# Weight inspection moved to ScalarE and spread through attention and the output projection, with a new staging tile for the FFN output rows

A Trainium2 kernel in Tile, reviewed for correctness before it was run.

## The reference

~~~python
import numpy as np
import jax
import jax.numpy as jnp
def _softmax(x, axis=-1):
    return jax.nn.softmax(x, axis=axis)
def _gelu(x):
    return jax.nn.gelu(x, approximate=True)
def _silu(x):
    return jax.nn.silu(x)
def _sigmoid(x):
    return jax.nn.sigmoid(x)
def _layernorm(x, axis=-1, eps=1e-05):
    m = jnp.mean(x, axis=axis, keepdims=True)
    v = jnp.var(x, axis=axis, keepdims=True)
    return (x - m) / jnp.sqrt(v + eps)
def _scatter_add(tgt, idx, src, axis=0):
    return tgt.at[idx].add(src)
def _segment_sum(src, seg, n):
    return jax.ops.segment_sum(src, seg, n)
kernel_name = 'mk_gnn_ffn_d1_gnn_r8_61fc6c'
def setup_inputs(seed: int=0):
    np.random.seed(seed)
    _w = jnp.asarray
    def _rec_inputs():
        import jax
        import jax.numpy as jnp
        _gk = jax.random.key(seed)
        x = -0.0005963 + 1.001 * jax.random.normal(jax.random.fold_in(_gk, 1), (384, 1024), jnp.float32)
        src = jax.random.randint(jax.random.fold_in(_gk, 2), (12288,), 0, 384, jnp.int32)
        dst = jnp.minimum((384 * jax.random.uniform(jax.random.fold_in(_gk, 3), (12288,)) ** 2.0).astype(jnp.int32), 3071)
        _o = jnp.argsort(dst, stable=True)
        src = src[_o]
        dst = dst[_o]
        edge_type_5 = jax.random.randint(jax.random.fold_in(_gk, 12), (12288,), 0, 5, jnp.int32)
        return (x, src, dst, edge_type_5)
    x, src, dst, edge_type_5 = _rec_inputs()
    def _L0_gnn_setup():
        import jax, jax.numpy as jnp
        import numpy as np
        N = 384
        E = 12288
        IN_F = 1024
        OUT_F = 1024
        H = 16
        D = OUT_F // H
        NUM_ETYPES = 4
        def _build_mask(edge_index, edge_type, edge_type_weights, dtype):
            src, dst = (edge_index[0], edge_index[1])
            w = jax.nn.softplus(edge_type_weights)
            mask = jnp.full((N, N), -jnp.inf, dtype=dtype)
            mask = mask.at[src, dst].set(w[edge_type - 1])
            diag = jnp.diagonal(mask)
            idx = jnp.arange(N)
            mask = mask.at[idx, idx].set(jnp.where(jnp.isneginf(diag), w[3], diag))
            return mask
        key = jax.random.key(seed)
        ks = jax.random.split(key, 20)
        p = lambda k, shape: jax.random.normal(k, shape, dtype=jnp.float32) * 0.02
        return {'x': jax.random.normal(ks[0], (N, IN_F), dtype=jnp.float32), 'edge_index': jax.random.randint(ks[1], (2, E), 0, N), 'edge_type': jax.random.randint(ks[2], (E,), 1, NUM_ETYPES + 1), 'edge_type_weights': jnp.ones((NUM_ETYPES,), jnp.float32) + 0.1 * jax.random.normal(ks[3], (NUM_ETYPES,), dtype=jnp.float32), 'wq': p(ks[4], (OUT_F, IN_F)), 'bq': p(ks[5], (OUT_F,)), 'wk': p(ks[6], (OUT_F, IN_F)), 'bk': p(ks[7], (OUT_F,)), 'wv': p(ks[8], (OUT_F, IN_F)), 'bv': p(ks[9], (OUT_F,)), 'wiq': p(ks[10], (OUT_F, OUT_F)), 'biq': p(ks[11], (OUT_F,)), 'wik': p(ks[12], (OUT_F, OUT_F)), 'bik': p(ks[13], (OUT_F,)), 'wiv': p(ks[14], (OUT_F, OUT_F)), 'biv': p(ks[15], (OUT_F,)), 'wo': p(ks[16], (OUT_F, OUT_F)), 'bo': p(ks[17], (OUT_F,))}
    _L0_gnn_all = _L0_gnn_setup()
    _L0_gnn_in = {k: v for k, v in _L0_gnn_all.items() if k in ('edge_type_weights', 'wq', 'bq', 'wk', 'bk', 'wv', 'bv', 'wiq', 'biq', 'wik', 'bik', 'wiv', 'biv', 'wo', 'bo')}
    del _L0_gnn_all
    def _L0_ffn_setup():
        import jax, jax.numpy as jnp
        import numpy as np
        D_IN, D_HID = (1024, 512)
        def _ternary(key, shape):
            return jax.random.randint(key, shape, -1, 2).astype(jnp.float32)
        def _tlin(x, w, s):
            return jnp.einsum('bsi,oi->bso', x, w) * s
        key = jax.random.key(seed)
        ks = jax.random.split(key, 12)
        inv = lambda fan: 1.0 / np.sqrt(fan).astype(np.float32)
        return {'x': jax.random.normal(ks[0], (4, 256, D_IN), dtype=jnp.float32), 'w1_w': _ternary(ks[1], (D_HID, D_IN)), 'w1_s': jax.random.uniform(ks[2], (D_HID,), dtype=jnp.float32) * inv(D_IN), 'w2_w': _ternary(ks[3], (D_HID, D_IN)), 'w2_s': jax.random.uniform(ks[4], (D_HID,), dtype=jnp.float32) * inv(D_IN), 'h1_w': _ternary(ks[5], (D_HID, D_HID)), 'h1_s': jax.random.uniform(ks[6], (D_HID,), dtype=jnp.float32) * inv(D_HID), 'h2_w': _ternary(ks[7], (D_HID, D_HID)), 'h2_s': jax.random.uniform(ks[8], (D_HID,), dtype=jnp.float32) * inv(D_HID), 'w3_w': _ternary(ks[9], (D_IN, D_HID)), 'w3_s': jax.random.uniform(ks[10], (D_IN,), dtype=jnp.float32) * inv(D_HID)}
    _L0_ffn_all = _L0_ffn_setup()
    _L0_ffn_in = {k: v for k, v in _L0_ffn_all.items() if k in ('w1_w', 'w1_s', 'w2_w', 'w2_s', 'h1_w', 'h1_s', 'h2_w', 'h2_s', 'w3_w', 'w3_s')}
    del _L0_ffn_all
    return {'x': x, 'src': src, 'dst': dst, 'edge_type_5': edge_type_5, 'L0_gnn_edge_type_weights': _L0_gnn_in['edge_type_weights'], 'L0_gnn_wq': _L0_gnn_in['wq'], 'L0_gnn_bq': _L0_gnn_in['bq'], 'L0_gnn_wk': _L0_gnn_in['wk'], 'L0_gnn_bk': _L0_gnn_in['bk'], 'L0_gnn_wv': _L0_gnn_in['wv'], 'L0_gnn_bv': _L0_gnn_in['bv'], 'L0_gnn_wiq': _L0_gnn_in['wiq'], 'L0_gnn_biq': _L0_gnn_in['biq'], 'L0_gnn_wik': _L0_gnn_in['wik'], 'L0_gnn_bik': _L0_gnn_in['bik'], 'L0_gnn_wiv': _L0_gnn_in['wiv'], 'L0_gnn_biv': _L0_gnn_in['biv'], 'L0_gnn_wo': _L0_gnn_in['wo'], 'L0_gnn_bo': _L0_gnn_in['bo'], 'L0_ffn_w1_w': _L0_ffn_in['w1_w'], 'L0_ffn_w1_s': _L0_ffn_in['w1_s'], 'L0_ffn_w2_w': _L0_ffn_in['w2_w'], 'L0_ffn_w2_s': _L0_ffn_in['w2_s'], 'L0_ffn_h1_w': _L0_ffn_in['h1_w'], 'L0_ffn_h1_s': _L0_ffn_in['h1_s'], 'L0_ffn_h2_w': _L0_ffn_in['h2_w'], 'L0_ffn_h2_s': _L0_ffn_in['h2_s'], 'L0_ffn_w3_w': _L0_ffn_in['w3_w'], 'L0_ffn_w3_s': _L0_ffn_in['w3_s']}
def reference(x, src, dst, edge_type_5, L0_gnn_edge_type_weights, L0_gnn_wq, L0_gnn_bq, L0_gnn_wk, L0_gnn_bk, L0_gnn_wv, L0_gnn_bv, L0_gnn_wiq, L0_gnn_biq, L0_gnn_wik, L0_gnn_bik, L0_gnn_wiv, L0_gnn_biv, L0_gnn_wo, L0_gnn_bo, L0_ffn_w1_w, L0_ffn_w1_s, L0_ffn_w2_w, L0_ffn_w2_s, L0_ffn_h1_w, L0_ffn_h1_s, L0_ffn_h2_w, L0_ffn_h2_s, L0_ffn_w3_w, L0_ffn_w3_s):
    import jax
    import jax.numpy as jnp
    def _L0_gnn_ref(x, edge_index, edge_type, edge_type_weights, wq, bq, wk, bk, wv, bv, wiq, biq, wik, bik, wiv, biv, wo, bo):
        import jax, jax.numpy as jnp
        import numpy as np
        N = 384
        E = 12288
        IN_F = 1024
        OUT_F = 1024
        H = 16
        D = OUT_F // H
        NUM_ETYPES = 4
        def _build_mask(edge_index, edge_type, edge_type_weights, dtype):
            src, dst = (edge_index[0], edge_index[1])
            w = jax.nn.softplus(edge_type_weights)
            mask = jnp.full((N, N), -jnp.inf, dtype=dtype)
            mask = mask.at[src, dst].set(w[edge_type - 1])
            diag = jnp.diagonal(mask)
            idx = jnp.arange(N)
            mask = mask.at[idx, idx].set(jnp.where(jnp.isneginf(diag), w[3], diag))
            return mask
        q = x @ wq.T + bq
        k = x @ wk.T + bk
        v = x @ wv.T + bv
        q2 = (q @ wiq.T + biq).reshape(N, H, D).transpose(1, 0, 2)
        k2 = (k @ wik.T + bik).reshape(N, H, D).transpose(1, 0, 2)
        v2 = (v @ wiv.T + biv).reshape(N, H, D).transpose(1, 0, 2)
        mask = _build_mask(edge_index, edge_type, edge_type_weights, x.dtype)
        scale = 1.0 / np.sqrt(D).astype(np.float32)
        scores = jnp.einsum('hnd,hmd->hnm', q2, k2) * scale + mask[None]
        attn = jax.nn.softmax(scores, axis=-1)
        out = jnp.einsum('hnm,hmd->hnd', attn, v2)
        out = out.transpose(1, 0, 2).reshape(N, OUT_F)
        return out @ wo.T + bo
    def _L0_ffn_ref(x, w1_w, w1_s, w2_w, w2_s, h1_w, h1_s, h2_w, h2_s, w3_w, w3_s):
        import jax, jax.numpy as jnp
        import numpy as np
        D_IN, D_HID = (1024, 512)
        def _ternary(key, shape):
            return jax.random.randint(key, shape, -1, 2).astype(jnp.float32)
        def _tlin(x, w, s):
            return jnp.einsum('bsi,oi->bso', x, w) * s
        h = jax.nn.silu(_tlin(x, w1_w, w1_s)) * _tlin(x, w2_w, w2_s)
        h = jax.nn.gelu(_tlin(h, h1_w, h1_s), approximate=False)
        h = jax.nn.gelu(_tlin(h, h2_w, h2_s), approximate=False)
        return _tlin(h, w3_w, w3_s)
    edge_index = jnp.stack([src, dst])
    x = x + _L0_gnn_ref(_layernorm(x, axis=-1), edge_index, edge_type_5, L0_gnn_edge_type_weights, L0_gnn_wq, L0_gnn_bq, L0_gnn_wk, L0_gnn_bk, L0_gnn_wv, L0_gnn_bv, L0_gnn_wiq, L0_gnn_biq, L0_gnn_wik, L0_gnn_bik, L0_gnn_wiv, L0_gnn_biv, L0_gnn_wo, L0_gnn_bo)
    x = x + _L0_ffn_ref(_layernorm(x, axis=-1)[None], L0_ffn_w1_w, L0_ffn_w1_s, L0_ffn_w2_w, L0_ffn_w2_s, L0_ffn_h1_w, L0_ffn_h1_s, L0_ffn_h2_w, L0_ffn_h2_s, L0_ffn_w3_w, L0_ffn_w3_s)[0]
    return x
_drawn_inputs = setup_inputs
def setup_inputs(seed=0):
    import zlib
    import numpy as np
    out = dict(_drawn_inputs(seed))
    spreads = {}
    factors = {}
    for name, (base, spread) in spreads.items():
        noise = np.random.default_rng([zlib.crc32(name.encode()), seed]).standard_normal(out[name].shape)
        drawn = base * np.exp(spread * noise) if base else spread * noise
        out[name] = jnp.asarray(drawn.astype(out[name].dtype))
    for name, factor in factors.items():
        out[name] = (out[name] * factor).astype(out[name].dtype)
    return out
~~~

## The kernel before

This version passed the check below.

~~~python
from contextlib import ExitStack
import concourse.bass as bass
import concourse.tile as tile
from concourse import mybir
from concourse.masks import make_identity
from concourse._compat import with_exitstack
FP = mybir.dt.float32
FR = mybir.dt.float32r
BF = mybir.dt.bfloat16
HF = mybir.dt.float16
I32 = mybir.dt.int32
AF = mybir.ActivationFunctionType
ALU = mybir.AluOpType
N = 384
F = 1024
FH = 512
E = 12288
H = 16
D = 64
P = 128
NT = N // P
KF = F // P
KH = FH // P
NCOL = E // P
DEEP = 2
AHEAD = 3
CHUNK = 8
CELLS = N * N
EPS = 1e-5
FAR = 1e30
BQ, BK, BV, BIQ, BIK, W1S, W2S, H1S, H2S = 0, 8, 16, 24, 32, 40, 44, 48, 52
NVEC = 56
@with_exitstack
def gnn_ffn_kernel(ctx: ExitStack, tc: tile.TileContext, x, edges, etw, vecs, rows,
                   wq, wiq, wk, wik, wv, wiv, wo, w1, w2, h1, h2, w3, out):
    nc = tc.nc
    const = ctx.enter_context(tc.tile_pool(name="const", bufs=1))
    wpool = ctx.enter_context(tc.tile_pool(name="weights", bufs=4))
    act = ctx.enter_context(tc.tile_pool(name="act", bufs=1))
    stage = ctx.enter_context(tc.tile_pool(name="stage", bufs=2))
    small = ctx.enter_context(tc.tile_pool(name="small", bufs=4))
    ps_mm = ctx.enter_context(tc.tile_pool(name="ps_mm", bufs=2, space=bass.MemoryType.PSUM))
    engines = mybir.EngineType
    order = ctx.enter_context(ExitStack())
    order.enter_context(tc.manual_schedule(
        engines={engines.SP, engines.Activation, engines.DVE, engines.PE}))
    xs = act.tile([P, NT, F], FP, name="xs")
    for queue, c in ((nc.sync, slice(0, FH)), (nc.scalar, slice(FH, F))):
        queue.dma_start(xs[:, 0, c], x[:P, c])
    for t in (1, 2):
        nc.sync.dma_start(xs[:, t, :], x[t * P:(t + 1) * P, :])
    ed = const.tile([P, 3, NCOL], I32, name="ed")
    nc.scalar.dma_start(ed, edges)
    wt = const.tile([P, 4], FP, name="wt")
    vec = const.tile([P, NVEC], FP, name="vec")
    row = const.tile([P, 3, F], FP, name="row")
    def load_small():
        nc.sync.dma_start(vec, vecs)
        nc.sync.dma_start(wt, bass.AP(tensor=etw.tensor, offset=etw.offset, ap=[[0, P], [1, 4]]))
    def load_rows():
        nc.sync.dma_start(row, bass.AP(tensor=rows.tensor, offset=rows.offset,
                                       ap=[[0, P], [F, 3], [1, F]]))
    def load_w(name, parts, rounded=False, between=None):
        w = wpool.tile([P, 8 * FH], FR if rounded else FP, tag="w", name=name)
        views, at = [], 0
        for src, c0, c1 in parts:
            k, n = src.shape[0] // P, c1 - c0
            v = w[:, at:at + k * n].rearrange("p (k n) -> p k n", k=k)
            queue = nc.gpsimd if rounded else nc.sync
            cuts = (0, n // 2, n) if between else (0, n)
            for a, b in zip(cuts, cuts[1:]):
                tc.keep_in_program_order(queue.dma_start(
                    v[:, :, a:b], src[:, c0 + a:c0 + b].rearrange("(k p) n -> p k n", p=P)))
                if a == 0 and between:
                    between()
            views.append(v)
            at += k * n
        return views
    ident = const.tile([P, P], FP, name="ident")
    make_identity(nc, ident)
    eps = const.tile([P, 1], FP, name="eps")
    nc.vector.memset(eps, EPS)
    ones = const.tile([P, 1], FP, name="ones")
    nc.vector.memset(ones, 1.0)
    negw = const.tile([P, 4], FP, name="negw")
    biqs = const.tile([P, KF], FP, name="biqs")
    nmask = const.tile([P, NT, N], FP, name="nmask")
    def statistics(t, st, i):
        nc.vector.bn_stats(st[:, i, :], xs[:, t, i * FH:(i + 1) * FH])
    def moments(t, st=None):
        if st is None:
            st = small.tile([P, 2, 6], FP, name="st")
            for i in range(2):
                statistics(t, st, i)
        mv = small.tile([P, 2], FP, name="mv")
        nc.vector.bn_aggr(mv, st.rearrange("p a b -> p (a b)"))
        sd = small.tile([P, 1], FP, name="sd")
        nc.scalar.activation(sd, mv[:, 1:2], AF.Sqrt, bias=eps, scale=1.0)
        rs = small.tile([P, 1], FP, name="rs")
        nc.vector.reciprocal(rs, sd)
        mr = small.tile([P, 1], FP, name="mr")
        nc.vector.scalar_tensor_tensor(mr, mv[:, 0:1], -1.0, rs, op0=ALU.mult, op1=ALU.mult)
        return mv, rs, mr
    def layernorm(t, xn, st=None):
        mv, rs, mr = moments(t, st)
        nc.vector.tensor_scalar(xn[:, :FH], xs[:, t, :FH], mv[:, 0:1], rs,
                                op0=ALU.subtract, op1=ALU.mult)
        nc.scalar.activation(xn[:, FH:], xs[:, t, FH:], AF.Identity, bias=mr, scale=rs)
    def matmul_T(w, src, o):
        nk = w.shape[1]
        ps = ps_mm.tile([P, 512], FP, tag="mm", name="ps")
        for k in range(nk):
            nc.tensor.matmul(ps[:, :N], lhsT=w[:, k, o * P:(o + 1) * P], rhs=src[:, k, :],
                             start=(k == 0), stop=(k == nk - 1))
        return ps[:, :N]
    def matmul_R(w, src, t):
        nk = w.shape[1]
        ps = ps_mm.tile([P, 512], FP, tag="mm", name="ps")
        for k in range(nk):
            nc.tensor.matmul(ps[:, :w.shape[2]], lhsT=src[:, k, t * P:(t + 1) * P], rhs=w[:, k, :],
                             start=(k == 0), stop=(k == nk - 1))
        return ps[:, :w.shape[2]]
    halves = lambda name, w: [(f"{name}{i}", [(w, i * FH, (i + 1) * FH)]) for i in range(2)]
    plan = (halves("wq", wq) + halves("wiq", wiq) + halves("wv", wv) + halves("wiv", wiv)
            + halves("wk", wk) + halves("wik", wik) + halves("wo", wo))
    ffn = [("w1", [(w1, 0, FH)]), ("w2", [(w2, 0, FH)]),
           ("h12", [(h1, 0, FH), (h2, 0, FH)]), ("w3", [(w3, 0, F)])]
    early = []
    queue = []
    def prefetch(between=None):
        if plan:
            queue.append(load_w(*plan.pop(0), between=between))
    prefetch(load_small)
    bits = const.tile([P, FH], I32, name="bits")
    pieces = [(w, i) for w in (w1, w2, h1, h2, w3)
              for i in range(w.shape[0] * w.shape[1] // (P * F))]
    def inspect(raws):
        for raw in raws:
            w, i = pieces.pop(0)
            nc.sync.dma_start(raw, bass.AP(tensor=w.tensor, offset=w.offset + i * P * F,
                                           ap=[[F, P], [1, F]]))
            for h in range(2):
                nc.vector.tensor_tensor(bits, bits, raw[:, h * FH:(h + 1) * FH].bitcast(I32),
                                        op=ALU.bitwise_or)
    q2T = act.tile([P, KF, N], FP, name="q2T")
    k2T = act.tile([P, KF, N], FP, name="k2T")
    v2 = act.tile([P, NT, F], FP, name="v2")
    xT = act.tile([P, KF, N], FP, tag="xT", name="xT")
    with tc.tile_pool(name="edge", bufs=1) as ep, tc.tile_pool(name="krow", bufs=2) as krp, \
            tc.tile_pool(name="table", bufs=1, space=bass.MemoryType.DRAM) as dram:
        tab = dram.tile([CELLS + DEEP * P, 1], FP, name="tab")
        keyd = dram.tile([NCOL, P], FP, name="keyd")
        nc.gpsimd.memset(nmask, 0.0)
        for t in range(NT):
            nc.gpsimd.affine_select(nmask[:, t, :], nmask[:, t, :], pattern=[[1, N]], base=-t * P,
                                    channel_multiplier=-1, compare_op=ALU.not_equal, fill=1.0)
        jp = ep.tile([P, DEEP * P], I32, name="jp")
        nc.gpsimd.iota(jp, pattern=[[1, DEEP * P]], base=0, channel_multiplier=-1)
        spare = ep.tile([P, CHUNK], FP, name="spare")
        nc.gpsimd.iota(spare, pattern=[[0, CHUNK // DEEP], [P, DEEP]], base=CELLS,
                       channel_multiplier=1, allow_small_or_imprecise_dtypes=True)
        later = ep.tile([P, DEEP * P], FP, name="later")
        bare = ep.tile([P, NT, N], FP, name="bare")
        edf = ep.tile([P, 2, NCOL], FP, name="edf")
        key = ep.tile([P, NCOL], FP, name="key")
        keyr = ep.tile([NCOL, P], FP, name="keyr")
        sp = ep.tile([P, 4, 4], FP, name="sp")
        sts = [small.tile([P, 2, 6], FP, name="st") for _ in range(NT)]
        mvs, sds, rss, mrs, xn = {}, {}, {}, {}, {}
        wide, narrow = slice(0, FH), slice(FH, F)
        def warm(n):
            pt = ps_up.tile([P, 4, P], FP, tag="up", name="pw")
            for i in range(n):
                nc.tensor.transpose(pt[:, i % 4, :], ident, ident)
        def deviation(t):
            mvs[t] = small.tile([P, 2], FP, name="mv")
            nc.vector.bn_aggr(mvs[t], sts[t].rearrange("p a b -> p (a b)"))
            sds[t] = small.tile([P, 1], FP, name="sd")
            nc.scalar.activation(sds[t], mvs[t][:, 1:2], AF.Sqrt, bias=eps, scale=1.0)
        def scales(t):
            rss[t] = small.tile([P, 1], FP, name="rs")
            nc.vector.reciprocal(rss[t], sds[t])
            mrs[t] = small.tile([P, 1], FP, name="mr")
            nc.vector.scalar_tensor_tensor(mrs[t], mvs[t][:, 0:1], -1.0, rss[t],
                                           op0=ALU.mult, op1=ALU.mult)
            xn[t] = stage.tile([P, F], FP, tag="stage", name="xn")
        def normal(t):
            nc.vector.tensor_scalar(xn[t][:, wide], xs[:, t, wide], mvs[t][:, 0:1], rss[t],
                                    op0=ALU.subtract, op1=ALU.mult)
            nc.scalar.activation(xn[t][:, narrow], xs[:, t, narrow], AF.Identity, bias=mrs[t],
                                 scale=rss[t])
        pts = {}
        def turned(t):
            for g in range(2):
                pts[t, g] = ps_up.tile([P, 4, P], FP, tag="up", name="pt")
                for i in range(4):
                    k = 4 * g + i
                    nc.tensor.transpose(pts[t, g][:, i, :], xn[t][:, k * P:(k + 1) * P], ident)
        def evicted(t, g, copy):
            copy(xT[:, 4 * g:4 * g + 4, t * P:(t + 1) * P], pts.pop((t, g)))
        with tc.tile_pool(name="ps_up", bufs=5, space=bass.MemoryType.PSUM) as ps_up:
            warm(24)
            statistics(0, sts[0], 0)
            statistics(0, sts[0], 1)
            deviation(0)
            statistics(1, sts[1], 0)
            scales(0)
            normal(0)
            turned(0)
            warm(10)
            statistics(1, sts[1], 1)
            deviation(1)
            evicted(0, 0, nc.scalar.copy)
            statistics(2, sts[2], 0)
            scales(1)
            normal(1)
            evicted(0, 1, nc.scalar.copy)
            turned(1)
            statistics(2, sts[2], 1)
            deviation(2)
            nc.vector.tensor_copy(edf, ed[:, 0:2, :])
            scales(2)
            normal(2)
            evicted(1, 0, nc.scalar.copy)
            nc.vector.scalar_tensor_tensor(key, edf[:, 0, :], float(N), edf[:, 1, :],
                                           op0=ALU.mult, op1=ALU.add)
            turned(2)
            kt = ps_mm.tile([P, 512], FP, tag="mm", name="kt")
            nc.tensor.transpose(kt[:NCOL, :P], key, ident)
            evicted(1, 1, nc.scalar.copy)
            evicted(2, 0, nc.vector.tensor_copy)
            evicted(2, 1, nc.scalar.copy)
            nc.vector.tensor_copy(keyr, kt[:NCOL, :P])
            nc.sync.dma_start(keyd, keyr)
        nc.vector.scalar_tensor_tensor(sp[:, 0, :], wt, -1.0, wt, op0=ALU.mult, op1=ALU.max)
        nc.scalar.activation(sp[:, 1, :], sp[:, 0, :], AF.Exp, scale=-1.0)
        nc.scalar.activation(sp[:, 2, :], sp[:, 1, :], AF.Ln, bias=1.0, scale=1.0)
        nc.vector.tensor_scalar(later, jp, 0.0, None, op0=ALU.is_gt)
        nc.vector.tensor_scalar(bare, nmask, 0.0, FAR, op0=ALU.is_equal, op1=ALU.mult)
        nc.vector.scalar_tensor_tensor(sp[:, 3, :], wt, 0.0, sp[:, 2, :], op0=ALU.max, op1=ALU.add)
        nc.vector.tensor_scalar(negw, sp[:, 3, :], -1.0, None, op0=ALU.mult)
        nc.vector.scalar_tensor_tensor(bare, nmask, negw[:, 3:4], bare, op0=ALU.mult, op1=ALU.add)
        cells = tab[:CELLS, 0].rearrange("(t p m) -> p t m", t=NT, p=P)
        cnt = ep.tile([P, NCOL], FP, name="cnt")
        cell = ep.tile([P, NCOL], I32, name="cell")
        val = ep.tile([P, NCOL], FP, name="val")
        def values():
            ty = ep.tile([P, NCOL], I32, name="ty")
            nc.vector.tensor_scalar(ty, ed[:, 2, :], 3.0, None, op0=ALU.add)
            ty3 = ep.tile([P, NCOL], I32, name="ty3")
            nc.vector.tensor_single_scalar(ty3, ty, 3, op=ALU.bitwise_and)
            for j in range(4):
                vj = ep.tile([P, NCOL], FP, tag="vj", name="vj")
                nc.vector.tensor_scalar(vj if j else val, ty3, float(j), negw[:, j:j + 1],
                                        op0=ALU.is_equal, op1=ALU.mult)
                if j:
                    nc.vector.tensor_add(val, val, vj)
        def keys(c0):
            n = min(CHUNK + DEEP - 1, NCOL - c0)
            kr = krp.tile([P, CHUNK + DEEP - 1, P], FP, tag="kr", name="kr")
            src = keyd[c0:c0 + n, :]
            nc.sync.dma_start(kr[:, :n, :], bass.AP(tensor=src.tensor, offset=src.offset,
                                                    ap=[[0, P], [P, n], [1, P]]))
            return kr.rearrange("p c j -> p (c j)")
        def targets(c0, krf):
            for j in range(CHUNK):
                c = c0 + j
                w = min(DEEP, NCOL - c) * P
                jk = krp.tile([P, DEEP * P], BF, tag="jk", name="jk")
                nc.vector.scalar_tensor_tensor(jk[:, :w], krf[:, j * P:j * P + w], key[:, c:c + 1],
                                               later[:, :w], op0=ALU.is_equal, op1=ALU.mult,
                                               accum_out=cnt[:, c:c + 1])
            s = slice(c0, c0 + CHUNK)
            lost = krp.tile([P, CHUNK], FP, tag="lost", name="lost")
            nc.vector.scalar_tensor_tensor(lost, cnt[:, s], 0.0, spare, op0=ALU.is_gt, op1=ALU.mult)
            nc.vector.tensor_tensor(cell[:, s], key[:, s], lost, op=ALU.max)
        sent = []
        def after(ins, earlier):
            tc.add_manual_dep(ins, earlier.name, mybir.DependencyInfo(
                mybir.DependencyClass.Sync, mybir.DependencyReason.DATA), reason="table")
        def scatter(c0):
            for c in range(c0, c0 + CHUNK):
                i = nc.gpsimd.indirect_dma_start(
                    out=tab, in_=val[:, c:c + 1], in_offset=None,
                    out_offset=bass.IndirectOffsetOnAxis(ap=cell[:, c:c + 1], axis=0)).ins
                for other in sent[-DEEP + 1:]:
                    tc.declare_no_dep(i, other, reason="no cell in common")
                if len(sent) >= DEEP:
                    after(i, sent[-DEEP])
                sent.append(i)
        nc.vector.tensor_scalar(biqs, vec[:, BIQ:BIQ + KF], -0.125, None, op0=ALU.mult)
        for c0 in range(0, NCOL, CHUNK):
            kr = keys(c0)
            if c0 == 0:
                nc.sync.dma_start(cells, bare)
                prefetch()
            targets(c0, kr)
            if c0 == 0:
                values()
            scatter(c0)
            if c0 in (2 * CHUNK, 5 * CHUNK):
                prefetch()
        load_rows()
        nc.vector.memset(bits, 0)
        read = nc.gpsimd.dma_start(nmask, cells).ins
        for i in sent[-DEEP:]:
            after(read, i)
        def project(src, name, bias, dst=None, scale=1.0):
            if dst is None:
                dst = act.tile([P, KF, N], FP, tag="t", name=name, bufs=2)
            for half in range(2):
                (w,) = queue.pop(0)
                for i in range(4):
                    o = 4 * half + i
                    ps = matmul_T(w, src, i)
                    nc.scalar.activation(dst[:, o, :], ps, AF.Identity, bias=bias[:, o:o + 1],
                                         scale=scale)
                prefetch()
            return dst
        qT = project(xT, "qT", vec[:, BQ:])
        project(qT, "q2T", biqs, dst=q2T, scale=-0.125)
        vT = project(xT, "vT", vec[:, BV:])
        for half in range(2):
            (w,) = queue.pop(0)
            c = slice(half * FH, (half + 1) * FH)
            for t in range(NT):
                ps = matmul_R(w, vT, t)
                nc.vector.tensor_add(v2[:, t, c], ps, row[:, 0, c])
            prefetch()
        for t in range(NT):
            tc.keep_in_program_order(
                nc.gpsimd.tensor_add(xs[:, t, :], xs[:, t, :], row[:, 1, :]))
        inspect([stage.tile([P, F], FP, tag="stage", name="raw") for _ in range(8)])
        kT = project(xT, "kT", vec[:, BK:])
    wik = [queue.pop(0)[0] for _ in range(2)]
    wos = [queue.pop(0)[0] for _ in range(2)]
    aT = act.tile([P, KF, N], FP, tag="xT", name="aT")
    ps_ff = ctx.enter_context(tc.tile_pool(name="ps_ff", bufs=4, space=bass.MemoryType.PSUM))
    def bank(name="ps"):
        return ps_ff.tile([P, 512], FP, tag="ff", name=name)
    def out_steps(ps, t, half, k0, k1):
        for k in range(k0, k1):
            nc.tensor.matmul(ps, lhsT=aT[:, k, t * P:(t + 1) * P], rhs=wos[half][:, k, :],
                             start=k == 0, stop=k == KF - 1)
        return k1
    def inspect_more(trio, n=0):
        if trio:
            raw = act.tile([P, NT, F], FP, tag="t", name="raw", bufs=2)
            inspect([raw[:, i, :] for i in range(NT)])
        inspect([stage.tile([P, F], FP, tag="stage", name="raw") for _ in range(n)])
    with tc.tile_pool(name="attn", bufs=1) as ap, \
            tc.tile_pool(name="ps_pt", bufs=2, space=bass.MemoryType.PSUM) as ps_pt:
        pTs = [act.tile([P, KF, N], FP, tag="t", name="pTa", bufs=2),
               ap.tile([P, 2 * NT, N], FP, name="pTb")]
        es, dens = {}, {}
        def project_k2():
            for o in range(KF):
                ps = ps_mm.tile([P, 512], FP, tag="mm", name="ps")
                for k in range(KF):
                    nc.tensor.matmul(ps[:, :N], lhsT=wik[o // 4][:, k, o % 4 * P:(o % 4 + 1) * P],
                                     rhs=kT[:, k, :], start=(k == 0), stop=(k == KF - 1))
                    if k == KF - 1:
                        nc.scalar.activation(k2T[:, o, :], ps[:, :N], AF.Identity,
                                             bias=vec[:, BIK + o:BIK + o + 1])
                        if o % 4 == 3:
                            early.append(load_w(*ffn[o // 4], rounded=True))
                    yield
        def scores(u):
            pair, t = divmod(u, NT)
            out = []
            for j in range(2):
                sc = bank("sc")
                r = slice(j * D, (j + 1) * D)
                nc.tensor.matmul(sc[:, :N], lhsT=q2T[r, pair, t * P:(t + 1) * P],
                                 rhs=k2T[r, pair, :], start=True, stop=True)
                out.append(sc)
            return out
        def exponentials(u, scs):
            t = u % NT
            es[u] = []
            dens[u] = small.tile([P, 2], FP, name="den")
            for j, sc in enumerate(scs):
                e = ap.tile([P, N], FP, tag="e", name="e", bufs=9)
                lo = small.tile([P, 1], FP, name="lo")
                nc.vector.tensor_tensor_reduce(e, sc[:, :N], nmask[:, t, :], 1.0, 3e38,
                                               op0=ALU.add, op1=ALU.min, accum_out=lo)
                nc.scalar.activation(e, e, AF.Exp, bias=lo, scale=-1.0,
                                     accum_out=dens[u][:, j:j + 1])
                es[u].append(e)
        def normalised(u):
            rd = small.tile([P, 2], FP, name="rd")
            nc.vector.reciprocal(rd, dens.pop(u))
            for j, e in enumerate(es[u]):
                nc.vector.tensor_scalar(e, e, rd[:, j:j + 1], None, op0=ALU.mult)
        def transposed(u):
            pair, t = divmod(u, NT)
            out = []
            for j, e in enumerate(es.pop(u)):
                pt = ps_pt.tile([P, NT, P], FP, tag="pt", name="pp")
                for m in range(NT):
                    nc.tensor.transpose(pt[:, m, :], e[:, m * P:(m + 1) * P], ident)
                out.append((pTs[pair % 2][:, j * NT:(j + 1) * NT, t * P:(t + 1) * P], pt))
            return out
        def weighted(pair):
            av = ps_mm.tile([P, 512], FP, tag="mm", name="av")
            for m in range(NT):
                for j in range(2):
                    h = 2 * pair + j
                    nc.tensor.matmul(av[j * D:(j + 1) * D, :N], lhsT=v2[:, m, h * D:(h + 1) * D],
                                     rhs=pTs[pair % 2][:, j * NT + m, :],
                                     start=(m == 0), stop=(m == NT - 1))
            nc.scalar.copy(aT[:, pair, :], av[:, :N])
        units = H // 2 * NT
        slots = [[0], *([u, u + 1] for u in range(1, units - 1, 2)), [units - 1]]
        loaded = small.tile([P, 1], FP, name="loaded")
        nc.scalar.activation(loaded, eps, AF.Exp)
        k2 = project_k2()
        done, pairs, left = 0, 0, (KF - AHEAD) * KF
        for _ in range(AHEAD * KF):
            next(k2)
        begun = []
        for s, new in enumerate(slots):
            old = slots[s - 1] if s else []
            scs = [scores(u) for u in new]
            for u, sc in zip(new, scs):
                exponentials(u, sc)
            if s >= 2 and max(slots[s - 2]) >= NT * pairs + NT - 1:
                weighted(pairs)
                pairs += 1
            for i in range(2):
                if i < len(old):
                    pt = transposed(old[i])
                    nc.vector.tensor_copy(*pt[0])
                    nc.scalar.copy(*pt[1])
                if i < len(new):
                    normalised(new[i])
                if i == 0:
                    share = min(7 + -(-(left - 7) * s // (len(slots) - 3)), left) - done
                    for _ in range(share):
                        next(k2)
                    done += share
                    if s >= len(slots) - 2:
                        if not begun:
                            begun.append((bank(), 0))
                        ps, k = begun.pop()
                        begun.append((ps, out_steps(ps, 0, 0, k, k + 3)))
        inspect_more(False, 2)
        out_steps(begun[0][0], 0, 0, KF - 2, KF - 1)
        begun = [(begun[0][0], KF - 1), (bank(), KF - 1)]
        out_steps(begun[1][0], 0, 1, 0, KF - 2)
        pt = transposed(units - 1)
        nc.scalar.copy(*pt[0])
        nc.vector.tensor_copy(*pt[1])
        out_steps(begun[1][0], 0, 1, KF - 2, KF - 1)
        begun.append((bank(), 4))
        out_steps(begun[2][0], 1, 0, 0, 4)
        weighted(pairs)
        out_steps(begun[2][0], 1, 0, 4, KF - 1)
        begun[2] = (begun[2][0], KF - 1)
    ps_out = ctx.enter_context(tc.tile_pool(name="ps_out", bufs=2, space=bass.MemoryType.PSUM))
    xn = act.tile([P, NT, F], FP, tag="v2", name="xn")
    x2 = [act.tile([P, KF, N], FR, tag=tag, name="x2") for tag in ("q2T", "k2T")]
    def remainder(lo, full, hi):
        nc.vector.tensor_tensor(lo, full, hi.bitcast(FP), op=ALU.subtract)
    def transpose_x2(t):
        for g in range(2):
            pt = ps_out.tile([P, 4, P], FP, tag="out", name="pt")
            for i in range(4):
                k = 4 * g + i
                nc.tensor.transpose(pt[:, i, :], xn[:, t, k * P:(k + 1) * P], ident)
            hi, lo = (x[:, 4 * g:4 * g + 4, t * P:(t + 1) * P] for x in x2)
            nc.scalar.copy(hi, pt)
            remainder(lo, pt, hi)
    def multiply_out(t, half):
        ps, k = begun.pop(0) if begun else (bank(), 0)
        out_steps(ps, t, half, k, KF)
        return ps
    def add_out(ps, t, half, st):
        c = slice(half * FH, (half + 1) * FH)
        nc.vector.tensor_add(xs[:, t, c], ps, xs[:, t, c])
        statistics(t, st, half)
    def gather_bits():
        n = FH
        while n > 1:
            n //= 2
            nc.vector.tensor_tensor(bits[:, :n], bits[:, :n], bits[:, n:2 * n], op=ALU.bitwise_or)
        nc.vector.tensor_single_scalar(bits[:, 0:1], bits[:, 0:1], 0xFFF, op=ALU.bitwise_and)
        bitf = small.tile([P, 1], FP, name="bitf")
        nc.vector.tensor_copy(bitf, bits[:, 0:1])
        return bitf
    inspect_more(True)
    for t in range(NT):
        st = small.tile([P, 2, 6], FP, name="st")
        add_out(multiply_out(t, 0), t, 0, st)
        if t == 1:
            bitf = gather_bits()
        elif t == 2:
            fl = ps_mm.tile([P, 512], FP, tag="mm", name="fl")
            nc.tensor.matmul(fl[:1, :1], lhsT=bitf, rhs=ones, start=True, stop=True)
            flag = const.tile([1, 1], I32, name="flag")
            nc.vector.tensor_copy(flag, fl[:1, :1])
            transpose_x2(1)
        ps = multiply_out(t, 1)
        if t == 2:
            low_bits = nc.values_load(flag[0:1, 0:1], min_val=0, max_val=P * 0xFFF)
        add_out(ps, t, 1, st)
        layernorm(t, xn[:, t, :], st)
        if t == 0:
            inspect_more(True)
            assert not pieces
        elif t == 1:
            transpose_x2(0)
    def rest(fast):
        parts = range(2 if fast else 1)
        def mm_T(ps, todo, o, rows):
            for n, (w, x, k) in enumerate(todo):
                nc.tensor.matmul(ps[:, rows], lhsT=w[:, k, o * P:(o + 1) * P], rhs=x[:, k, rows],
                                 start=n == 0, stop=n == len(todo) - 1)
        def products(w, src):
            return [(w, src[i], k) for i in parts for k in range(w.shape[1])]
        def accumulate(groups, nk):
            for k in range(nk):
                for ps, operands in groups:
                    for i in parts:
                        l, r = operands(i, k)
                        nc.tensor.matmul(ps, lhsT=l, rhs=r, start=(i, k) == (0, 0),
                                         stop=(i, k) == (len(parts) - 1, nk - 1))
        taken = []
        def bank():
            taken.append(len(taken) % 3)
            if taken[-1] == 2:
                return ps_mm.tile([P, 512], FP, tag="mm", name="ps")
            return ps_ff.tile([P, 512], FP, tag="ff", name="ps")
        if not fast:
            plan.extend(ffn)
            for _ in ffn:
                prefetch()
            (w1s,), (w2s,), h12, (w3s,) = [queue.pop(0) for _ in ffn]
            transpose_x2(NT - 1)
            x2T = [act.tile([P, KF, N], FP, tag="xT", name="x2T")]
            nc.vector.tensor_add(x2T[0], x2[0].bitcast(FP), x2[1].bitcast(FP))
        else:
            (w1s,), (w2s,) = early
            h12, (w3s,) = [load_w(*p, rounded=True) for p in ffn[2:]]
            x2T = x2
        def hidden():
            a = act.tile([P, KF, N], FR if fast else FP, tag="t", name="g", bufs=2)
            return [a[:, i * KH:(i + 1) * KH, :] for i in parts]
        g = hidden()
        order_ff = [(o, w) for o in range(KH) for w in (w1s, w2s)]
        ahead = {}
        if fast:
            two, one = slice(0, 2 * P), slice(2 * P, N)
            for n, (o, w) in enumerate(order_ff[:3]):
                if n == 2:
                    transpose_x2(NT - 1)
                ahead[o, id(w)] = bank()
                mm_T(ahead[o, id(w)], products(w, x2T), o, two)
        for o in range(KH):
            ps = []
            for w in (w1s, w2s):
                p = ahead.get((o, id(w)))
                if p is None:
                    p = bank()
                    mm_T(p, products(w, x2T), o, slice(0, N))
                else:
                    mm_T(p, products(w, x2T), o, one)
                ps.append(p[:, :N])
            sl = stage.tile([P, N], FP, tag="sl", name="sl")
            nc.scalar.activation(sl, ps[0], AF.Silu, scale=vec[:, W1S + o:W1S + o + 1])
            full = stage.tile([P, N], FP, tag="gf", name="gf") if fast else g[0][:, o, :]
            nc.vector.scalar_tensor_tensor(full, ps[1], vec[:, W2S + o:W2S + o + 1], sl,
                                           op0=ALU.mult, op1=ALU.mult)
            if fast:
                nc.scalar.copy(g[0][:, o, :], full)
                remainder(g[1][:, o, :], full, g[0][:, o, :])
        for w, s in zip(h12, (H1S, H2S)):
            g2 = hidden()
            for some in (range(3), range(3, KH)):
                ps = [(bank()[:, :N], lambda i, k, o=o: (w[:, k, o * P:(o + 1) * P], g[i][:, k, :]))
                      for o in some]
                accumulate(ps, KH)
                for o, (p, _) in zip(some, ps):
                    full = stage.tile([P, N], FP, tag="gf", name="gf") if fast else g2[0][:, o, :]
                    nc.scalar.activation(full, p, AF.Gelu, scale=vec[:, s + o:s + o + 1])
                    if fast:
                        nc.vector.tensor_copy(g2[0][:, o, :], full)
                        remainder(g2[1][:, o, :], full, g2[0][:, o, :])
            g = g2
        half = FH // 2
        ends = [(t, a, a + FH) for t in range(NT) for a in (0, FH)][:-1]
        ends += [(NT - 1, FH, FH + half), (NT - 1, FH + half, F)]
        for some in (ends[:3], *([e] for e in ends[3:])):
            ps = [(bank()[:, :b - a], lambda i, k, t=t, a=a, b=b: (
                g[i][:, k, t * P:(t + 1) * P], w3s[:, k, a:b])) for t, a, b in some]
            accumulate(ps, KH)
            for (t, a, b), (p, _) in zip(some, ps):
                y = stage.tile([P, FH], FP, tag="stage", name="y")
                n = b - a
                nc.vector.tensor_mul(y[:, :n], p, row[:, 2, a:b])
                nc.vector.tensor_add(y[:, :n], y[:, :n], xs[:, t, a:b])
                nc.sync.dma_start(out[t * P:(t + 1) * P, a:b], y[:, :n])
    with tc.If(low_bits == 0, preferred_fallthrough_block=True) as exact:
        rest(True)
    with exact.Else():
        rest(False)
    order.close()
def kernel(**inputs):
    import numpy as np
    import concourse.bacc as bacc
    from concourse.bass_utils import run_bass_kernel_spmd
    a = {k: np.asarray(v) for k, v in inputs.items()}
    g = lambda n: a["L0_gnn_" + n]
    f = lambda n: a["L0_ffn_" + n]
    T = lambda w: np.ascontiguousarray(w.T)
    col = lambda v: v.reshape(-1, P).T
    ins = {
        "x": np.ascontiguousarray(a["x"]),
        "edges": np.ascontiguousarray(np.stack(
            [a[n].reshape(NCOL, P).T for n in ("src", "dst", "edge_type_5")], axis=1)),
        "etw": np.ascontiguousarray(g("edge_type_weights")),
        "vecs": np.ascontiguousarray(np.concatenate(
            [col(g(n)) for n in ("bq", "bk", "bv", "biq", "bik")]
            + [col(f(n)) for n in ("w1_s", "w2_s", "h1_s", "h2_s")], axis=1)),
        "rows": np.ascontiguousarray(np.stack([g("biv"), g("bo"), f("w3_s")])),
        **{n: T(g(n)) for n in ("wq", "wiq", "wk", "wik", "wv", "wiv", "wo")},
        **{n: T(f(n + "_w")) for n in ("w1", "w2", "h1", "h2", "w3")},
    }
    nc = bacc.Bacc("TRN2", target_bir_lowering=False, num_devices=1)
    args = [nc.dram_tensor(f"in_{n}", v.shape, mybir.dt.from_np(v.dtype), kind="ExternalInput").ap()
            for n, v in ins.items()]
    out = nc.dram_tensor("out", (N, F), FP, kind="ExternalOutput").ap()
    with tile.TileContext(nc) as tc:
        gnn_ffn_kernel(tc, *args, out)
    r = run_bass_kernel_spmd(nc, [{f"in_{n}": v for n, v in ins.items()}], core_ids=[0])
    return r.results[0]["out"]
~~~

## The change

The change takes the test for exactly representable FFN weights off VectorE. Each 128x1024 piece is read by a ScalarE Copy over the low 16 bits of its words, and the sum goes into one column of `lows`. A max, a clamp to 1 and a matmul with `ones` turn the columns into the branch flag. The loads are spread over the attention slots and the output projection so that they hide behind other work, and the final rows get one whole `y` tile in the `v2` storage so that output stores no longer wait for two staging buffers.

~~~diff
--- before.py
+++ after.py
@@ -8,8 +8,9 @@
 FR = mybir.dt.float32r
 BF = mybir.dt.bfloat16
 HF = mybir.dt.float16
 I32 = mybir.dt.int32
+U16 = mybir.dt.uint16
 AF = mybir.ActivationFunctionType
 ALU = mybir.AluOpType
 N = 384
 F = 1024
@@ -130,19 +131,20 @@
     def prefetch(between=None):
         if plan:
             queue.append(load_w(*plan.pop(0), between=between))
     prefetch(load_small)
-    bits = const.tile([P, FH], I32, name="bits")
     pieces = [(w, i) for w in (w1, w2, h1, h2, w3)
               for i in range(w.shape[0] * w.shape[1] // (P * F))]
+    lows = const.tile([P, len(pieces)], FP, name="lows")
     def inspect(raws):
         for raw in raws:
+            at = lows.shape[1] - len(pieces)
             w, i = pieces.pop(0)
             nc.sync.dma_start(raw, bass.AP(tensor=w.tensor, offset=w.offset + i * P * F,
                                            ap=[[F, P], [1, F]]))
-            for h in range(2):
-                nc.vector.tensor_tensor(bits, bits, raw[:, h * FH:(h + 1) * FH].bitcast(I32),
-                                        op=ALU.bitwise_or)
+            low = raw.bitcast(U16).rearrange("p (f two) -> p f two", two=2)[:, :, 0]
+            junk = stage.tile([P, F], BF, tag="junk", name="junk", bufs=1)
+            nc.scalar.activation(junk, low, AF.Copy, accum_out=lows[:, at:at + 1])
     q2T = act.tile([P, KF, N], FP, name="q2T")
     k2T = act.tile([P, KF, N], FP, name="k2T")
     v2 = act.tile([P, NT, F], FP, name="v2")
     xT = act.tile([P, KF, N], FP, tag="xT", name="xT")
@@ -300,9 +302,8 @@
             scatter(c0)
             if c0 in (2 * CHUNK, 5 * CHUNK):
                 prefetch()
         load_rows()
-        nc.vector.memset(bits, 0)
         read = nc.gpsimd.dma_start(nmask, cells).ins
         for i in sent[-DEEP:]:
             after(read, i)
         def project(src, name, bias, dst=None, scale=1.0):
@@ -329,9 +330,8 @@
             prefetch()
         for t in range(NT):
             tc.keep_in_program_order(
                 nc.gpsimd.tensor_add(xs[:, t, :], xs[:, t, :], row[:, 1, :]))
-        inspect([stage.tile([P, F], FP, tag="stage", name="raw") for _ in range(8)])
         kT = project(xT, "kT", vec[:, BK:])
     wik = [queue.pop(0)[0] for _ in range(2)]
     wos = [queue.pop(0)[0] for _ in range(2)]
     aT = act.tile([P, KF, N], FP, tag="xT", name="aT")
@@ -443,9 +443,10 @@
                         if not begun:
                             begun.append((bank(), 0))
                         ps, k = begun.pop()
                         begun.append((ps, out_steps(ps, 0, 0, k, k + 3)))
-        inspect_more(False, 2)
+            if s in (1, 3, 5, 7, 9, 10):
+                inspect_more(False, 1)
         out_steps(begun[0][0], 0, 0, KF - 2, KF - 1)
         begun = [(begun[0][0], KF - 1), (bank(), KF - 1)]
         out_steps(begun[1][0], 0, 1, 0, KF - 2)
         pt = transposed(units - 1)
@@ -478,39 +479,32 @@
     def add_out(ps, t, half, st):
         c = slice(half * FH, (half + 1) * FH)
         nc.vector.tensor_add(xs[:, t, c], ps, xs[:, t, c])
         statistics(t, st, half)
-    def gather_bits():
-        n = FH
-        while n > 1:
-            n //= 2
-            nc.vector.tensor_tensor(bits[:, :n], bits[:, :n], bits[:, n:2 * n], op=ALU.bitwise_or)
-        nc.vector.tensor_single_scalar(bits[:, 0:1], bits[:, 0:1], 0xFFF, op=ALU.bitwise_and)
-        bitf = small.tile([P, 1], FP, name="bitf")
-        nc.vector.tensor_copy(bitf, bits[:, 0:1])
-        return bitf
     inspect_more(True)
     for t in range(NT):
         st = small.tile([P, 2, 6], FP, name="st")
         add_out(multiply_out(t, 0), t, 0, st)
-        if t == 1:
-            bitf = gather_bits()
-        elif t == 2:
+        if t == 2:
             fl = ps_mm.tile([P, 512], FP, tag="mm", name="fl")
-            nc.tensor.matmul(fl[:1, :1], lhsT=bitf, rhs=ones, start=True, stop=True)
+            nc.tensor.matmul(fl[:1, :1], lhsT=any_low, rhs=ones, start=True, stop=True)
             flag = const.tile([1, 1], I32, name="flag")
             nc.vector.tensor_copy(flag, fl[:1, :1])
             transpose_x2(1)
         ps = multiply_out(t, 1)
         if t == 2:
-            low_bits = nc.values_load(flag[0:1, 0:1], min_val=0, max_val=P * 0xFFF)
+            low_bits = nc.values_load(flag[0:1, 0:1], min_val=0, max_val=P)
         add_out(ps, t, 1, st)
         layernorm(t, xn[:, t, :], st)
         if t == 0:
+            inspect_more(True, 1)
+        elif t == 1:
+            transpose_x2(0)
             inspect_more(True)
             assert not pieces
-        elif t == 1:
-            transpose_x2(0)
+            any_low = small.tile([P, 1], FP, name="any_low")
+            nc.vector.tensor_reduce(any_low, lows, axis=mybir.AxisListType.X, op=ALU.max)
+            nc.vector.tensor_scalar(any_low, any_low, 1.0, None, op0=ALU.min)
     def rest(fast):
         parts = range(2 if fast else 1)
         def mm_T(ps, todo, o, rows):
             for n, (w, x, k) in enumerate(todo):
@@ -586,21 +580,20 @@
                     if fast:
                         nc.vector.tensor_copy(g2[0][:, o, :], full)
                         remainder(g2[1][:, o, :], full, g2[0][:, o, :])
             g = g2
+        y = act.tile([P, NT, F], FP, tag="v2", name="y")
         half = FH // 2
         ends = [(t, a, a + FH) for t in range(NT) for a in (0, FH)][:-1]
         ends += [(NT - 1, FH, FH + half), (NT - 1, FH + half, F)]
         for some in (ends[:3], *([e] for e in ends[3:])):
             ps = [(bank()[:, :b - a], lambda i, k, t=t, a=a, b=b: (
                 g[i][:, k, t * P:(t + 1) * P], w3s[:, k, a:b])) for t, a, b in some]
             accumulate(ps, KH)
             for (t, a, b), (p, _) in zip(some, ps):
-                y = stage.tile([P, FH], FP, tag="stage", name="y")
-                n = b - a
-                nc.vector.tensor_mul(y[:, :n], p, row[:, 2, a:b])
-                nc.vector.tensor_add(y[:, :n], y[:, :n], xs[:, t, a:b])
-                nc.sync.dma_start(out[t * P:(t + 1) * P, a:b], y[:, :n])
+                nc.vector.tensor_mul(y[:, t, a:b], p, row[:, 2, a:b])
+                nc.vector.tensor_add(y[:, t, a:b], y[:, t, a:b], xs[:, t, a:b])
+                nc.sync.dma_start(out[t * P:(t + 1) * P, a:b], y[:, t, a:b])
     with tc.If(low_bits == 0, preferred_fallthrough_block=True) as exact:
         rest(True)
     with exact.Else():
         rest(False)
~~~

## The check

The check is the build for the chip, then a run in the instruction-level simulator with its race detector on. The run must end, and the outputs must be finite and agree with the reference within bounds. The ways it can end:

A. it passes
B. a data race: two accesses to the same memory (SBUF, PSUM or DRAM) that nothing orders, a PSUM bank conflict among them
C. a semaphore race: a wait that different increments can meet, or an increment or clear that is not ordered with a wait and can change what the wait sees
D. deadlock or hang: instructions wait on each other for ever, whether the build finds the cycle, the simulator stops, or the run times out
E. NaN or inf turns up in an output or on the way
F. wrong values: finite, but they differ from the reference by more than the check allows
G. a read of memory that was never written or still holds another tile's data, or an access out of bounds
H. the build refuses the kernel: no space, an operand or instruction that the hardware rules do not allow, or a check of the builder such as low-precision accumulation
I. the chip stops the program with an error

## The review, before the run

**Piece count.** `pieces` holds 4 + 4 + 2 + 2 + 4 = 16 entries. There are 13 slots, so `s in (1, 3, 5, 7, 9, 10)` fires six times. The trio before the output loop makes 9, `inspect_more(True, 1)` at `t == 0` makes 13, and the trio at `t == 1` makes 16. `assert not pieces` holds. `at` runs from 0 to 15, so every column of `lows` is written before `tensor_reduce` reads it. Safe.

**Low-half view.** `raw.bitcast(U16)` doubles the last dimension, and element 0 of each pair is the low half of the word. Weights of 0 and ±1 have zero low halves, so the sum is exactly 0 and the fast branch runs. Any other low half gives a positive sum. Testing 16 bits is stricter than the old 0xFFF mask, so the flag only errs towards the slow path. The narrowing bitcast and Copy with `accum_out` are new here but look legal, and the accumulator is fp32. Safe.

**Flag.** After `op0=ALU.min` each partition holds 0 or 1, the matmul counts at most 128, and `max_val=P` fits. `any_low` is written at the end of `t == 1` and read at `t == 2`. Safe.

**Staging slots.** Raw tiles rotate over two `stage` slots. SP issues a load once the ScalarE read of the slot's earlier raw is done, and that read is earlier in program order. The three `t` trios need `kT`, `pTa` or the first trio to be free, and all of those finish earlier. `junk` has one slot, written only by ScalarE. No cycle.

**Space.** `bits` (2 KiB per partition) goes, and `junk` (2 KiB) and `lows` (64 bytes) come. A rough total is 211.4 KB per partition against about 208 KiB (about 212,800 bytes). It is tight, but only 64 bytes above the version that built.

**Numerics.** The output arithmetic is unchanged: multiply by `row[:, 2, a:b]`, add `xs`, store disjoint slices of `y`.

**Least trusted: `y = act.tile([P, NT, F], FP, tag="v2", name="y")`.** `act` has `bufs=1`, so tag `v2` has one slot. Its holders in turn are `v2`, `xn` and now `y`.

`xn` is allocated outside the branch, and its last rows are read inside both bodies. `rest(True)` calls `transpose_x2(NT - 1)` after two early matmul groups, and `rest(False)` calls it after its weight loads. A tile's slot is freed by one release that depends on all its accessors. For `xn` those include the transposes in the `Else` body.

The first write of `y` in the `If` body, `nc.vector.tensor_mul(y[:, t, a:b], ...)`, needs that slot. The release it waits for cannot come before the `Else` body, or the point after both bodies. The `If` body is scheduled as a unit, so it cannot finish without the slot.

The old code never did this. Its `y` came from `stage`, whose earlier tiles had all been read before the branch. `x2T` takes `xT`, where `aT` is finished. The `t` tiles before the branch are finished too. The fast weight loads can use the two slots that `wos` leaves. The slow loads can also make do with two, because `w1s` and `w2s` are released inside that body. So the earlier pass does not show that a slot held by a tile read in both bodies can be reused in the first.

The change survives only if releases are tracked separately for each branch. In that case the fast path is ordered, with PE reading `xn` long before DVE writes `y`. Nothing in the code forces such a split. The alternative outcome is a cycle over slots found during the build.

Chances: A 33%, B 2%, C 1%, D 52%, E 1%, F 2%, G 3%, H 5%, I 1%.

Forecast: D

## The result

The version deadlocked.

~~~text
DeadlockException: Deadlock detected!
Tile y_2605 (needed by I-2633, InstTensorTensor from kernel.py::593) is waiting for a slot of tag 'v2' of pool 'act' (bufs=1); all of that tag's slots are held by xn_2109.
Tile ps_2678 (needed by I-2679, InstMatmult from kernel.py::520) is waiting for a slot of tag 'ff' of pool 'ps_ff' (bufs=4); all of that tag's slots are held by ps_2606, ps_2608, ps_2642, ps_2666.
If the tiles on a line above must be live at the same time, raise bufs= for their tag or give some of them another tag.
  line 626, in kernel: with tile.TileContext(nc) as tc:
~~~

## The repair

A later version passed the same check. Against the failing version:

~~~diff
--- before.py
+++ after.py
@@ -581,7 +581,7 @@
                         nc.vector.tensor_copy(g2[0][:, o, :], full)
                         remainder(g2[1][:, o, :], full, g2[0][:, o, :])
             g = g2
-        y = act.tile([P, NT, F], FP, tag="v2", name="y")
+        y = act.tile([P, NT, F], FP, tag="t", name="y", bufs=2)
         half = FH // 2
         ends = [(t, a, a + FH) for t in range(NT) for a in (0, FH)][:-1]
         ends += [(NT - 1, FH, FH + half), (NT - 1, FH + half, F)]
~~~

## Why

**The lines.** Outside the branch, `xn = act.tile([P, NT, F], FP, tag="v2", name="xn")` takes the only slot of tag `v2`, because `act` has `bufs=1`. Inside `rest`, the change adds `y = act.tile([P, NT, F], FP, tag="v2", name="y")`. `rest` is built twice, as `rest(True)` in the `If` and as `rest(False)` in the `Else`, and both bodies call `transpose_x2(NT - 1)`, which reads `xn`.

**Code order.** First come the writes of `xn` and the transposes of its blocks 0 and 1. Then come the `xn` reads of the fast body, the fast body's `y`, and after it the `xn` reads of the `Else` body. The holder is older than the waiter, but its last readers come after the waiter. The slot is freed by one release that depends on every access.

**Which body waits.** The numbers fit one counter for tiles and instructions. After y_2605 the first group takes three banks, 2606 to 2608. With `KH` = 4, three groups and two parts, `accumulate` issues 24 matmuls, 2609 to 2632. The next number is I-2633, the first `tensor_mul` into `y`. The slow body has one part and would issue 12. So the waiter is in the fast body, at the first entry of `ends`.

**The second line is a consequence.** DVE is among the engines passed to `manual_schedule`, so every later `tensor_mul` stands behind I-2633, and no output bank is read out. Before these groups `bank()` has been called 16 times (8 + 4 + 4), so the seven output groups come from calls 16 to 22. Every call whose index is 2 modulo 3 takes a `ps_mm` bank.

| call | pool | tile |
|---|---|---|
| 16 | ps_ff | 2606 |
| 17 | ps_mm | 2607 |
| 18 | ps_ff | 2608 |
| 19 | ps_ff | 2642 |
| 20 | ps_mm | 2654 |
| 21 | ps_ff | 2666 |
| 22 | ps_ff | 2678 |

Calls 16, 18, 19 and 21 fill the four `ff` slots, exactly the holders printed. The last group, ps_2678 for I-2679, asks for a fifth.

**Why `xn` is still held.** PE has reached the last output group, which follows the fast body's transposes in program order. DVE has reached I-2633. Every access to `xn` before that point has been placed. What remains is the `Else` body's read, or a release after it. The fast body is scheduled as a unit and cannot end while `y` has no slot, so the `Else` body is never reached. The fast body waits for `xn`'s slot, and that slot waits for work behind the fast body.

**The repair.** One line changes: `y = act.tile([P, NT, F], FP, tag="t", name="y", bufs=2)`. A `y` tile has 3 × 1024 columns and a `t` tile 8 × 384, both 3072 fp32, so the slots do not grow. In each body the three `hidden()` tiles precede `y` on two slots. `y` takes the slot of the first layer's `g2`, whose last readers are the second layer's matmuls, earlier in the same body. No tile of tag `t` is read in both bodies.

This removes the wait itself and is a cure, not a silencing of the check. The repaired version keeps the rest of the change (`lows`, `junk`, the new inspection points and `any_low`) and passes, so none of that caused the failure. The `ff` pool stays at four banks, which confirms that its shortage was secondary.

**Not settled.** The message does not show whether the release sits at the `Else` body's last read or after both bodies. Whether a second `v2` slot would fit in SBUF is not run.

## On a chip

No harm on a chip is shown, because the build stopped on leaving `with tile.TileContext(nc) as tc:` and there was no program to load. By the code only one body runs, and in the fast body the `xn` transposes feed the products that `y` is computed from, so the fault lies in slot allocation; this rests on the tool message and the code.

## The review in hindsight

The review was right, in letter and in cause. The deciding step was to list the holders of tag `v2` in turn and then ask where the last reader of `xn` stands: "The release it waits for cannot come before the `Else` body, or the point after both bodies." It joined this to the fact that the `If` body is scheduled as a unit.

It also explained why the earlier pass proved nothing here: the old `y` came from `stage`, whose earlier tiles had all been read before the branch. It left open a separate release for each branch, and the run closes that. It did not follow the stall on into the `ff` banks, but that line of the message is only the backlog behind the same wait.

## What to carry to other kernels

When a tile allocated inside one body of a branch takes over a tag, list who holds that tag's slots and find the last access to each holder in code order, over both bodies. A holder made before the branch and read in both bodies is not free inside the first body, even if that body has finished with it. Look instead for a tag whose earlier tiles were last accessed before the branch, or were made and last accessed earlier in the same body, and trace the other waits for its slots too. In a deadlock report with several waiting tiles, look for the one whose wait explains the others before adding buffers.
